# A change to a kernel

A Trainium2 kernel in raw Bass. Each change is traced through the code before it is run; then its result is given, and at the end why.

## The inputs

From the reference program:

~~~python
kernel_name = 'mk_perceiver_d1_seqx_r2_05b1f0'
~~~

The reference program's inputs, by name, type and shape:

~~~text
x: float32 [32, 32, 512]
ctx_1024: float32 [32, 257, 512]
mask_1x1xSxS2_ik0: int32 [1, 1, 32, 257]
L0_xattn_W_q: float32 [512, 512]
L0_xattn_b_q: float32 [512]
L0_xattn_W_k: float32 [512, 512]
L0_xattn_b_k: float32 [512]
L0_xattn_W_v: float32 [512, 512]
L0_xattn_b_v: float32 [512]
L0_xattn_W_o: float32 [512, 512]
L0_xattn_b_o: float32 [512]
L0_attn_Wq: float32 [512, 512]
L0_attn_Wk: float32 [512, 512]
L0_attn_Wv: float32 [512, 512]
L0_attn_Wg: float32 [512, 512]
L0_attn_bg: float32 [512]
L0_attn_Wo: float32 [512, 512]
L0_attn_bo: float32 [512]
L0_attn_ln_gamma: float32 [512]
L0_attn_ln_beta: float32 [512]
L0_ffn_W1: float32 [2048, 512]
L0_ffn_b1: float32 [2048]
L0_ffn_W2: float32 [512, 2048]
L0_ffn_b2: float32 [512]
~~~

## The kernel

This version passes the check below. Parts that the changes do not touch are left out, as marked.

~~~python
from contextlib import ExitStack
import numpy as np
import concourse.bass as bass
from concourse import mybir
ALU = mybir.AluOpType
ACT = mybir.ActivationFunctionType
AX_X = mybir.AxisListType.X
F32 = mybir.dt.float32
F32R = mybir.dt.float32r
BF16 = mybir.dt.bfloat16
I32 = mybir.dt.int32
RADD = bass.bass_isa.ReduceOp.add
P = 128
B, S, D = 32, 32, 512
KEYS = 257
KPAD = KEYS + 1
H, DH = 16, 32
C = D // P
HG = P // DH
T = B * S // P
SPT = P // S
FF = 2048
FC = FF // P
SCALE = float(DH) ** -0.5
MASKED = -(2.0 ** 100)
# ... lines 26 to 30 left out
def build_block(nc, x, ctx_t, last_t, mask, head_mask, ident, decay,
                w_xq, w_xk, w_xv, w_xo, w_q, w_k, w_v, w_g, w_o, w_1, w_2,
                b_xq, b_xk, b_xv, b_xo, b_g, b_o, gamma, beta, b_1, b_2, last_values, out):
    with ExitStack() as stack:
# ... lines 35 to 39 left out
        def sem(name):
            return stack.enter_context(nc.semaphore(name))
        K = 1024
        X = sb("X", [T, D], F32, 0)
        w1q = sb("w1q", [C, FF], BF16, 16 * K)
        w2q = sb("w2q", [FC, D], BF16, 32 * K)
        idf = sb("idf", [P], F32, 48 * K)
        idb = sb("idb", [P], BF16, 48 * K + 512)
# ... lines 48 to 55 left out
        x_norm, t_norm = norm_vectors("x", T), norm_vectors("t", 1)
        r_norm, y_norm = norm_vectors("r", 1), norm_vectors("y", 1)
        eps_ln, eps_retention = vec("eps_ln", [T]), vec("eps_retention", [1])
        minus_half, minus_one = vec("minus_half", [T]), vec("minus_one", [2])
        nmax, rowsum, rrow = vec("nmax", [C]), vec("rowsum", [C]), vec("rrow", [C])
        bxq, bxk, bxv = vec("bxq", [C]), vec("bxk", [C]), vec("bxv", [C])
        carrier = vec("carrier", [8])
        hmask = vec("hmask", [HG])
# ... lines 64 to 67 left out
        lastT = vec("lastT", [C, B])
        U = 51 * K
        assert small_at <= U
        R = U + 80 * K
        END = 229344 - BASE
        wk, wv = pair("wk", [C, D], U), pair("wv", [C, D], U + 16 * K)
        qT = pair("qT", [C, B * S], U + 32 * K)
        OT = sb("OT", [C, B * S], F32, U + 64 * K)
        row_xo = sb("row_xo", [D], F32, U + 64 * K)
        xT, wxq = pair("xT", [C, B * S], R), pair("wxq", [C, D], R + 32 * K)
        stage = [sb(f"stage{i}", [C, D], F32, R + 48 * K + 8 * K * i) for i in range(2)]
        xn = sb("xn", [2, D], F32, R + 64 * K)
        vlast = sb("vlast", [D], F32, R + 68 * K)
        ctxs = [pair("ctx0", [C, KPAD], R), pair("ctx1", [C, KPAD], R + 8256)]
        kT = pair("kT", [C, KPAD], R + 16512)
        at = R + 24768
        vals = sb("vals", [2, 2, D], F32, at)
        qbd = [pair("qbd0", [C, HG, S], at + 8 * K), pair("qbd1", [C, HG, S], at + 12 * K)]
        pT = sb("pT", [2, C, P], F32, at + 16 * K)
        last_part, o_sb = sb("last_part", [C, DH], F32, at + 20 * K), sb("o_sb", [C, DH], F32, at + 20 * K + 512)
        mbias = sb("mbias", [KEYS], F32, at + 22 * K)
        assert at + 22 * K + 4 * KEYS <= R + 48 * K
        at = R + 64 * K
        probs = sb("probs", [C, KEYS], F32, at)
        mask_i = sb("mask_i", [KEYS], I32, at + 6208 + 4128)
        mbias_early = sb("mbias_early", [KEYS], F32, at + 6208 + 4128 + 1056)
        raw = sb("raw", [C, KPAD], F32, at + 6208)
        v_last = [sb(f"v_last{i}", [C, DH], F32, at + 4160 + 512 * i) for i in range(2)]
        assert at + 6208 + 4128 + 1056 + 4 * KEYS <= END
        wxo = pair("wxo", [C, D], U + 48 * K)
        oT = pair("oT", [C, B * S], R)
        wt = {n: pair("w" + n, [C, D], U + 16 * K * m) for m, n in enumerate("qkvgo")}
        dec = sb("dec", [HG, C, P], F32, R + 32 * K)
        row_b1 = sb("row_b1", [FF], F32, R + 40 * K)
        row_gamma, row_beta, row_bg, row_bo, row_b2 = (
            sb(f"row_{n}", [D], F32, R + 64 * K + 2 * K * m) for m, n in enumerate(("gamma", "beta", "bg", "bo", "b2")))
        tn, rT_sb = sb("tn", [D], F32, R), sb("rT_sb", [C, P], F32, R)
        tT = pair("tT", [C, P], R + 2 * K)
        q_sb, k_sb = sb("q_sb", [D], F32, R + 6 * K), sb("k_sb", [D], F32, R + 8 * K)
        tqT, tkT = sb("tqT", [C, P], F32, R + 10 * K), sb("tkT", [C, P], F32, R + 12 * K)
        gT = pair("gT", [C, P], R + 10 * K)
        v_sb, z_sb, th_sb = (sb(n, [D], F32, R + (14 + 2 * m) * K) for m, n in enumerate(("v_sb", "z_sb", "th_sb")))
        s_sb = sb("s_sb", [HG, C, P], F32, R + 20 * K)
        r_sb, y_sb = sb("r_sb", [D], F32, R + 28 * K), sb("y_sb", [D], F32, R + 30 * K)
        h_sb, hq = sb("h_sb", [FF], F32, R + 48 * K), sb("hq", [FF], BF16, R + 56 * K)
        hqT = sb("hqT", [FC, P], BF16, R + 60 * K)
        yq, yqT = sb("yq", [D], BF16, R + 74 * K), sb("yqT", [C, P], BF16, R + 75 * K)
# ... lines 115 to 121 stand in the diff
        x_stats, x_moments, x_veps, x_rstd = sem("x_stats"), sem("x_moments"), sem("x_veps"), sem("x_rstd")
        x_scaled, x_turned, xT_high, xT_low = sem("x_scaled"), sem("x_turned"), sem("xT_high"), sem("xT_low")
        last_projected, last_kept, last_stored = sem("last_projected"), sem("last_kept"), sem("last_stored")
        q_projected, q_high, q_low = sem("q_projected"), sem("q_high"), sem("q_low")
        context_landed, context_high, context_split = sem("context_landed"), sem("context_high"), sem("context_split")
        last_landed, heads_spread = [sem("last0_landed"), sem("last1_landed")], sem("heads_spread")
        keys_projected, keys_high, keys_low = sem("keys_projected"), sem("keys_high"), sem("keys_low")
        values_projected, values_kept = sem("values_projected"), sem("values_kept")
        scores_ready, scores_masked, exps_ready = sem("scores_ready"), sem("scores_masked"), sem("exps_ready")
        sums_inverted, probs_ready = sem("sums_inverted"), sem("probs_ready")
        probs_turned, probs_kept = sem("probs_turned"), sem("probs_kept")
        last_weighed, mixed, mixed_kept = sem("last_weighed"), sem("mixed"), sem("mixed_kept")
        mixed_turned, OT_kept = sem("mixed_turned"), sem("OT_kept")
        ffn_landed = [sem("ffn0_landed"), sem("ffn1_landed")]
        ffn_summed, ffn_step, ffn_scaled = sem("ffn_summed"), sem("ffn_step"), sem("ffn_scaled")
        o_high, o_low, o_projected, o_added = sem("o_high"), sem("o_low"), sem("o_projected"), sem("o_added")
        rows_landed = sem("rows_landed")
        t_stats, t_moments, t_veps, t_rstd = sem("t_stats"), sem("t_moments"), sem("t_veps"), sem("t_rstd")
        t_scaled, t_turned, tT_high, tT_low = sem("t_scaled"), sem("t_turned"), sem("tT_high"), sem("tT_low")
        t_projected, qkv_kept = sem("t_projected"), sem("qkv_kept")
        gates_biased, tanh_ready, gates_ready = sem("gates_biased"), sem("tanh_ready"), sem("gates_ready")
        qk_turned, tqT_kept, tkT_kept = sem("qk_turned"), sem("tqT_kept"), sem("tkT_kept")
        s_ready, s_decayed, retained = sem("s_ready"), sem("s_decayed"), sem("retained")
        rT_kept, r_turned = sem("rT_kept"), sem("r_turned")
        r_stats, r_moments, r_veps, r_rstd = sem("r_stats"), sem("r_moments"), sem("r_veps"), sem("r_rstd")
        r_scaled, r_shifted, r_gated = sem("r_scaled"), sem("r_shifted"), sem("r_gated")
        g_turned, gT_high, gT_low = sem("g_turned"), sem("gT_high"), sem("gT_low")
        r_projected, r_added, t_rebiased = sem("r_projected"), sem("r_added"), sem("t_rebiased")
        y_stats, y_moments, y_veps, y_rstd = sem("y_stats"), sem("y_moments"), sem("y_veps"), sem("y_rstd")
        y_scaled, y_step, y_rounded, y_ready = sem("y_scaled"), sem("y_step"), sem("y_rounded"), sem("y_ready")
        y_turned, yT_kept = sem("y_turned"), sem("yT_kept")
        hidden, h_biased, h_active = sem("hidden"), sem("h_biased"), sem("h_active")
        h_step, h_rounded, h_ready = sem("h_step"), sem("h_rounded"), sem("h_ready")
        h_turned, hT_kept = sem("h_turned"), sem("hT_kept")
        ffn_projected, ffn_biased, out_ready, stored = (
            sem("ffn_projected"), sem("ffn_biased"), sem("out_ready"), sem("stored"))
        block = stack.enter_context(nc.Block())
        def later(n):
            return not isinstance(n, int) or n >= 1
        def hold(dve, place, signal, value):
            dve.wait_ge(signal, value)
            dve.memset(carrier[:, place:place + 1], 0.0)
        def chunked(w):
            return w.rearrange("(c p) n -> p c n", p=P)
        def product(pe, to, left, right):
            for c in range(C):
                for i, j in ((0, 0), (0, 1), (1, 0)):
                    last = pe.matmul(to, left(i, c), right(j, c), start=(c == 0 and i + j == 0),
                                     stop=(c == C - 1 and i == 1))
# ... lines 171 to 177 stand in the diff
        tail_rows = [(dec[:, :, :, :], decay), (row_b1[:, :], b_1.unsqueeze(0).broadcast_to([P, FF]))]
        tail_rows += [(r[:, :], v.unsqueeze(0).broadcast_to([P, D])) for r, v in (
            (row_gamma, gamma), (row_beta, beta), (row_bg, b_g), (row_bo, b_o), (row_b2, b_2))]
        def staged_ready(eng, n):
            eng.wait_ge(stage_landed[n % 2], 16 * (n // 2 + 1))
        QKVG_BANK = (0, 1, 3, 2)
        S_BANK = (5, 6, 3, 1)
        UP_BANK = (5, 6, 3, 4)
        @block.sync
        def _(sp):
            def load_weight(n):
                if n >= 2:
                    sp.wait_ge(weights_low, n - 1)
# ... lines 191 to 198 stand in the diff
            sp.dma_start(raw[:, :, 0:KEYS], ctx_t[:, :, 0, :].rearrange("c p k -> p c k")).then_inc(context_landed, 16)
            sp.wait_ge(last_kept, 1)
            sp.dma_start(last_values, vlast[0:B, :].rearrange("b (j w) -> b j w", j=HG)).then_inc(last_stored, 16)
            sp.wait_ge(last_stored, 16)
            def load_last(b, par):
                sp.dma_start(v_last[par][:, :, :],
                             last_values[bass.ds(b, 1), :, :].rearrange("b j w -> (b j) w").unsqueeze(1).broadcast_to(
                                 [HG, S, C * DH])).then_inc(last_landed[par], 16)
            load_last(0, 0)
            def load(b, par):
                sp.wait_ge(context_split, b)
                sp.dma_start(raw[:, :, 0:KEYS],
                             ctx_t[:, :, bass.ds(b, 1), :].rearrange("c p b k -> p c (b k)")).then_inc(context_landed, 16)
                if later(b - 1):
                    sp.wait_ge(last_weighed, b - 1)
                load_last(b, par)
            load(1, 1)
            with sp.Fori(1, B // 2) as i:
                load(2 * i, 0)
                load(2 * i + 1, 1)
            sp.wait_ge(ffn_step, 24)
            for n in range(3, 5):
                load_weight(n)
            sp.wait_ge(OT_kept, B)
            for dst, src in tail_rows:
                sp.dma_start(dst, src).then_inc(rows_landed, 16)
            for n in range(5, len(staged_weights)):
                load_weight(n)
            with sp.Fori(0, T) as t:
                sp.wait_ge(out_ready, t + 1)
                sp.dma_start(out[bass.ds(t * P, P), :], X[:, bass.ds(t, 1), :].rearrange("p t d -> p (t d)")).then_inc(stored, 16)
# ... lines 230 to 255 stand in the diff
                for m in range(C):
                    if m == 0 and later(b):
                        pe.wait_ge(keys_low, 4 * b)
                    if m in (1, 2) and later(b):
                        pe.wait_ge(values_kept, 2 * b - 2 + m)
                    if m == 3:
                        pe.wait_ge(keys_low, 4 * b + 1)
                    product(pe, bank[m % 3][:, 0:KPAD], lambda i, c: wk[i][:, c, m * P:(m + 1) * P],
                            lambda j, c: ctxs[par][j][:, c, :]).then_inc(keys_projected, 1)
            def project_values(b, par, half):
                pe.wait_ge(keys_low, 4 * b + 2 + half)
                product(pe, bank[1 + half][:, :], lambda i, c: ctxs[par][i][:, c, half * P:(half + 1) * P],
                        lambda j, c: wv[j][:, c, :]).then_inc(values_projected, 1)
            def score(b, par):
# ... lines 270 to 273 left out
                for g in range(C):
                    for i, j in ((0, 0), (0, 1), (1, 0)):
                        last = pe.matmul(bank[4 + g][:, 0:KPAD], qbd[par][i][:, g, :, :].rearrange("p j q -> p (j q)"),
                                         kT[j][:, g, :], start=(i + j == 0), stop=(i == 1))
                    last.then_inc(scores_ready, 1)
            def turn(b):
                pe.wait_ge(probs_ready, 4 * b + 4)
                for half in range(2):
                    for g in range(C):
                        last = pe.transpose(bank[4 + half][:, g * P:(g + 1) * P],
                                            probs[:, g, half * P:(half + 1) * P], idf[:, :])
                    last.then_inc(probs_turned, 1)
            def mix(b, par):
# ... lines 287 to 290 left out
                for g in range(C):
                    for half in range(2):
                        for j in range(HG):
                            h = HG * g + j
                            last = pe.matmul(bank[3][DH * j:DH * (j + 1), g * DH:(g + 1) * DH],
                                             pT[:, half, g, j * S:(j + 1) * S], vals[:, par, half, h * DH:(h + 1) * DH],
                                             start=(half == 0), stop=(half == 1))
                last.then_inc(mixed, 1)
            def turn_mixed(b):
                pe.wait_ge(mixed_kept, b + 1)
                pe.transpose(bank[3][:, P:2 * P], o_sb[:, :, :].rearrange("p g w -> p (g w)"), idf[:, :]).then_inc(mixed_turned, 1)
# ... lines 302 to 314 left out
            with pe.Fori(1, B // 2) as i:
                sequence(2 * i, 0)
                sequence(2 * i + 1, 1)
            turn_mixed(B - 2)
            turn(B - 1)
            mix(B - 1, 1)
            turn_mixed(B - 1)
            pe.wait_ge(weights_low, 4)
            pe.wait_ge(o_low, C)
            for t in range(T):
                if t >= 2:
                    pe.wait_ge(o_added, t - 1)
                product(pe, bank[t % 2][:, :], lambda i, c: oT[i][:, c, t * P:(t + 1) * P],
                        lambda j, c: wxo[j][:, c, :]).then_inc(o_projected, 1)
            pe.wait_ge(o_added, T)
            pe.wait_ge(weights_low, len(staged_weights))
            def turn_tokens(t):
# ... lines 332 to 334 left out
                for c in range(C):
                    last = pe.transpose(bank[2][:, c * P:(c + 1) * P], tn[:, c * P:(c + 1) * P], idf[:, :])
                last.then_inc(t_turned, 1)
            def project_tokens(t, n, ffn=True):
# ... lines 339 to 348 left out
                product(pe, bank[QKVG_BANK[n]][:, :], lambda i, c: tT[i][:, c, :],
                        lambda j, c: wt["qkvg"[n]][j][:, c, :]).then_inc(t_projected, 1)
            def turn_queries_keys(t):
                for n, source in enumerate((q_sb, k_sb)):
                    pe.wait_ge(qkv_kept, 3 * t + 1 + n)
                    for c in range(C):
                        last = pe.transpose(bank[n][:, c * P:(c + 1) * P], source[:, c * P:(c + 1) * P], idf[:, :])
                    last.then_inc(qk_turned, 1)
            def retention_scores(t):
                pe.wait_ge(tqT_kept, t + 1)
                pe.wait_ge(tkT_kept, t + 1)
                for j in range(HG):
                    if j == 2:
                        pe.wait_ge(qkv_kept, 3 * t + 3)
                    rows = slice(DH * j, DH * (j + 1))
# ... lines 364 to 367 left out
            def retain(t, ffn=True):
                if ffn:
                    pe.wait_ge(ffn_biased, t - 1)
                for j in range(HG):
                    pe.wait_ge(s_decayed, 4 * t + j + 1)
                    for g in range(C):
                        h = HG * g + j
# ... lines 375 to 377 left out
            def turn_retained(t):
                pe.wait_ge(rT_kept, t + 1)
                for c in range(C):
                    last = pe.transpose(bank[7][:, c * P:(c + 1) * P], rT_sb[:, c, :], idf[:, :])
                last.then_inc(r_turned, 1)
            def turn_gated(t):
                pe.wait_ge(r_gated, t + 1)
                for c in range(C):
                    last = pe.transpose(bank[2][:, c * P:(c + 1) * P], r_sb[:, c * P:(c + 1) * P], idf[:, :])
                last.then_inc(g_turned, 1)
            def project_gated(t, ffn=True):
# ... lines 389 to 391 left out
                product(pe, bank[4][:, :], lambda i, c: gT[i][:, c, :],
                        lambda j, c: wt["o"][j][:, c, :]).then_inc(r_projected, 1)
            def turn_quantised(t):
                pe.wait_ge(y_ready, t + 1)
                for c in range(C):
                    last = pe.transpose(bank_b[0][:, c * P:(c + 1) * P], yq[:, c * P:(c + 1) * P], idb[:, :])
# ... lines 398 to 405 left out
            def turn_hidden(t):
                for half in range(2):
                    pe.wait_ge(h_ready, 2 * t + 1 + half)
                    for c in range(FC // 2):
                        f = half * FC // 2 + c
                        last = pe.transpose(bank_b[5 + half][:, c * P:(c + 1) * P], hq[:, f * P:(f + 1) * P], idb[:, :])
# ... lines 412 to 445 left out
                    feed_up(t - 1, (0, 1))
                if front:
                    turn_retained(t)
                if back:
                    feed_up(t - 1, (2, 3))
            turn_tokens(0)
            tail(0, back=False, down=False)
            tail(1, down=False)
            with pe.Fori(2, T - 1) as t:
                tail(t)
            tail(T - 1, more=False)
            tail(T, front=False, more=False)
# ... lines 458 to 484 stand in the diff
                               bias=bxk[:, m:m + 1]).then_inc(keys_high, 1)
            def exponentiate(b, g):
                act.wait_ge(scores_masked, 4 * b + g + 1)
                act.activation(probs[:, g, :], probs[:, g, :], ACT.Exp, bias=nmax[:, g:g + 1], scale=-1.0,
                               accum_out=rowsum[:, g:g + 1]).then_inc(exps_ready, 1)
            def keep_values(b, par, half):
                act.wait_ge(values_projected, 2 * b + half + 1)
                act.activation(vals[:, par, half, :], bank[1 + half][:, :], ACT.Copy).then_inc(values_kept, 1)
            def keep_turned(b):
                for half in range(2):
                    act.wait_ge(probs_turned, 2 * b + half + 1)
                    act.activation(pT[:, half, :, :], bank[4 + half][:, :].rearrange("p (g n) -> p g n", g=C), ACT.Copy).then_inc(probs_kept, 1)
            def keep_output(b):
                act.wait_ge(mixed_turned, b + 1)
                act.activation(OT[:, :, bass.ds(b * S, S)], bank[3][:, P:2 * P].rearrange("p (j q) -> p j q", j=HG),
                               ACT.Copy).then_inc(OT_kept, 1)
# ... lines 501 to 528 left out
            with act.Fori(C + 1, B // 2) as i:
                sequence(2 * i, 0)
                sequence(2 * i + 1, 1)
            keep_output(B - 2)
            for g in range(C):
                exponentiate(B - 1, g)
            act.wait_ge(q_low, 2 * C)
            act.wait_ge(heads_spread, 2 * B)
            split_weight(3)
            keep_turned(B - 1)
            keep_output(B - 1)
            act.wait_ge(OT_kept, B)
            for g in range(C):
                act.activation(oT[0][:, g, :], OT[:, g, :], ACT.Identity, bias=bxv[:, g:g + 1]).then_inc(o_high, 1)
            for n in range(4, len(staged_weights)):
# ... lines 544 to 547 left out
                split_weight(n)
            def tokens_high(t):
                act.wait_ge(t_turned, t + 1)
                act.activation(tT[0][:, :, :], bank[2][:, :].rearrange("p (c n) -> p c n", c=C), ACT.Copy).then_inc(tT_high, 1)
            def keep_projected(t, n):
                act.wait_ge(t_projected, 4 * t + n + 1)
                act.activation((q_sb, k_sb, v_sb)[n][:, :], bank[QKVG_BANK[n]][:, :], ACT.Copy).then_inc(qkv_kept, 1)
            def keep_queries_keys(t):
                for n, (to, kept) in enumerate(((tqT, tqT_kept), (tkT, tkT_kept))):
                    act.wait_ge(qk_turned, 2 * t + n + 1)
                    act.activation(to[:, :, :], bank[n][:, :].rearrange("p (c n) -> p c n", c=C), ACT.Copy).then_inc(kept, 1)
            def activate_hidden(t):
                for n in range(4):
                    act.wait_ge(h_biased, 4 * t + n + 1)
                    part = h_sb[:, n * 512:(n + 1) * 512]
                    act.activation(part, part, ACT.Gelu).then_inc(h_active, 1)
            def tail(t, front=True, back=True, down=True, more=True):
# ... lines 565 to 569 left out
                if back:
                    act.wait_ge(g_turned, t)
                    act.activation(gT[0][:, :, :], bank[2][:, :].rearrange("p (c n) -> p c n", c=C), ACT.Copy,
# ... lines 573 to 575 left out
                if down:
                    for half in range(2):
                        act.wait_ge(h_turned, 2 * (t - 2) + half + 1)
                        act.activation(hqT[:, half * FC // 2:(half + 1) * FC // 2, :],
                                       bank_b[5 + half][:, :].rearrange("p (c n) -> p c n", n=P), ACT.Copy).then_inc(hT_kept, 1)
# ... lines 581 to 586 left out
                if back:
                    act.wait_ge(y_turned, t)
                    act.activation(yqT[:, :, :], bank_b[0][:, 0:D].rearrange("p (c n) -> p c n", c=C), ACT.Copy).then_inc(yT_kept, 1)
                if front:
                    act.wait_ge(retained, t + 1)
                    act.activation(rT_sb[:, :, :], bank[7][:, :].rearrange("p (g n) -> p g n", g=C), ACT.Copy).then_inc(rT_kept, 1)
# ... lines 593 to 597 left out
            tail(T - 1, more=False)
            tail(T, front=False, more=False)
            tail(T + 1, front=False, back=False, more=False)
        @block.gpsimd
        def _(pool):
            pool.memset(minus_half[:, :], -0.5).then_inc(exponents_set, 1)
            pool.memset(minus_one[:, :], -1.0).then_inc(exponents_set, 1)
            pool.memset(eps_ln[:, :], ATT_EPS).then_inc(exponents_set, 1)
            pool.memset(eps_retention[:, :], RET_EPS).then_inc(exponents_set, 1)
            pool.wait_ge(exponents_set, 4)
            def invert_deviation(norm, eps, n, n_moments, moments, veps, rstd, t):
                _, mom, ve, rs = norm
                pool.wait_ge(moments, n_moments)
# ... lines 611 to 617 stand in the diff
                               ALU.add).then_inc(residual_biased, 1)
            pool.wait_ge(q_low, 2 * C)
            def spread_heads(b, par):
                if later(b - 1):
                    pool.wait_ge(scores_ready, 4 * (b - 1))
                for i in range(2):
                    source = qT[i][:, :, bass.ds(b * S, S)].bitcast(F32).unsqueeze(2).broadcast_to([P, C, HG, S])
                    pool.tensor_tensor(qbd[par][i][:, :, :, :], source,
                                       hmask[:, :].unsqueeze(1).unsqueeze(3).broadcast_to([P, C, HG, S]),
                                       ALU.mult).then_inc(heads_spread, 1)
            w1_chunks = [w_1[c * P:(c + 1) * P, :] for c in range(C)]
            w2_chunks = [w_2[c * 512:(c + 1) * 512, :].rearrange("(f p) d -> p f d", p=P) for c in range(C)]
            chunks = (w1_chunks + w2_chunks) * 2
# ... lines 631 to 639 left out
            def scale_weights():
                steps = (
# ... lines 642 to 644 left out
                    lambda: pool.tensor_scalar(w_scale[:, :], w_total[:, :], 1.0 / (FF * D), QUANT_EPS, ALU.mult, ALU.max),
# ... lines 646 to 649 left out
            def quantise_chunk(n, between):
                m = n - 8
                chunk_ready(n)
                at = flat[n % 2]
                to = w1q[:, m, :] if m < C else w2q[:, 4 * (m - C):4 * (m - C + 1), :].rearrange("p f d -> p (f d)")
                pool.tensor_scalar(at, at, w_inv[:, m // C:m // C + 1], ROUND, ALU.mult, ALU.add).then_inc(ffn_step, 1)
                pool.wait_ge(ffn_step, 3 * m + 1)
                pool.tensor_scalar(at, at, ROUND, 1.0, ALU.subtract, ALU.min).then_inc(ffn_step, 1)
                pool.wait_ge(ffn_step, 3 * m + 2)
                between()
                pool.tensor_scalar(to, at, -1.0, None, ALU.max).then_inc(ffn_step, 1)
                pool.wait_ge(ffn_step, 3 * m + 3)
                if n + 2 < 16:
                    load_chunk(n + 2)
# ... lines 664 to 669 stand in the diff
                spread_heads(2 + n, n % 2)
                pass_chunk(n)
            scale_weights()
            for n in range(8, 16):
                spread_heads(2 * n - 6, 0)
                quantise_chunk(n, lambda: spread_heads(2 * n - 5, 1))
            with pool.Fori(13, B // 2) as i:
                spread_heads(2 * i, 0)
                spread_heads(2 * i + 1, 1)
            def add_bias(t):
                pool.wait_ge(t_scaled, t + 1)
                at = X[:, bass.ds(t, 1), :].rearrange("p t d -> p (t d)")
                pool.tensor_tensor(at, at, row_bo[:, :], ALU.add).then_inc(t_rebiased, 1)
            def deviations(t):
                invert_deviation(t_norm, eps_ln, 1, t + 2, t_moments, t_veps, t_rstd, t + 1)
                add_bias(t + 1)
                invert_deviation(y_norm, eps_ln, 1, t, y_moments, y_veps, y_rstd, t - 1)
                invert_deviation(r_norm, eps_retention, 1, t + 1, r_moments, r_veps, r_rstd, t)
            invert_deviation(t_norm, eps_ln, 1, 1, t_moments, t_veps, t_rstd, 0)
            pool.wait_ge(rows_landed, 16 * len(tail_rows))
            add_bias(0)
            invert_deviation(t_norm, eps_ln, 1, 2, t_moments, t_veps, t_rstd, 1)
            add_bias(1)
            invert_deviation(r_norm, eps_retention, 1, 1, r_moments, r_veps, r_rstd, 0)
            with pool.Fori(1, T - 1) as t:
                deviations(t)
            invert_deviation(y_norm, eps_ln, 1, T - 1, y_moments, y_veps, y_rstd, T - 2)
            invert_deviation(r_norm, eps_retention, 1, T, r_moments, r_veps, r_rstd, T - 1)
            invert_deviation(y_norm, eps_ln, 1, T, y_moments, y_veps, y_rstd, T - 1)
        @block.vector
        def _(dve):
            def split_weight(n):
                dve.wait_ge(weights_high, n + 1)
# ... lines 703 to 742 stand in the diff
            def split_context(b, par):
                dve.wait_ge(context_landed, 16 * b + 16)
                if later(b - 1):
                    dve.wait_ge(values_projected, 2 * (b - 1))
                high, low = ctxs[par]
                dve.tensor_copy(high[:, :, :], raw[:, :, :]).then_inc(context_high, 1)
                dve.wait_ge(context_high, b + 1)
                dve.tensor_tensor(low[:, :, :], raw[:, :, :], high[:, :, :].bitcast(F32),
                                  ALU.subtract).then_inc(context_split, 1)
            def mask_scores(b, g):
                if g == 0 and later(b):
                    hold(dve, 5, last_weighed, b)
                hold(dve, g, scores_ready, 4 * b + g + 1)
                dve.tensor_tensor_reduce(out=probs[:, g, :], in0=bank[4 + g][:, 0:KEYS], in1=mbias[:, :], scale=-SCALE,
                                         scalar=BIG, op0=ALU.add, op1=ALU.min,
                                         accum_out=nmax[:, g:g + 1]).then_inc(scores_masked, 1)
            def keep_keys_low(b, m):
                dve.wait_ge(keys_high, 4 * b + m + 1)
                dve.scalar_tensor_tensor(out=kT[1][:, m, :], in0=bank[m % 3][:, 0:KPAD], scalar=bxk[:, m:m + 1],
                                         in1=kT[0][:, m, :].bitcast(F32), op0=ALU.add, op1=ALU.subtract).then_inc(keys_low, 1)
            def invert_sums(b, pair_):
                dve.wait_ge(exps_ready, 4 * b + 2 * pair_ + 2)
                part = slice(2 * pair_, 2 * pair_ + 2)
                dve.reciprocal(rrow[:, part], rowsum[:, part]).then_inc(sums_inverted, 1)
            def normalise(b, g):
                dve.wait_ge(sums_inverted, 2 * b + g // 2 + 1)
                dve.tensor_scalar(probs[:, g, :], probs[:, g, :], rrow[:, g:g + 1], None, ALU.mult).then_inc(probs_ready, 1)
            def weigh_last(b, par, nth):
# ... lines 771 to 774 left out
                dve.tensor_tensor(last_part[:, :, :], v_last[par][:, :, :],
                                  probs[:, :, KEYS - 1:KEYS].broadcast_to([P, C, DH]), ALU.mult).then_inc(last_weighed, 1)
# ... lines 777 to 812 left out
            with dve.Fori(1, B // 2 - 1) as i:
                sequence(2 * i, 0, i)
                sequence(2 * i + 1, 1, i)
            sequence(B - 2, 0, B // 2 - 1)
            sequence(B - 1, 1, B // 2 - 1, more=False)
            for g in range(C):
                mask_scores(B - 1, g)
            softmax(B - 1)
            split_weight(3)
            weigh_last(B - 1, 1, B // 2 - 1)
            keep_mixed(B - 1)
            for g in range(C):
                dve.wait_ge(o_high, g + 1)
                dve.scalar_tensor_tensor(out=oT[1][:, g, :], in0=OT[:, g, :], scalar=bxv[:, g:g + 1],
                                         in1=oT[0][:, g, :].bitcast(F32), op0=ALU.add, op1=ALU.subtract).then_inc(o_low, 1)
            split_weight(4)
            for t in range(T):
                dve.wait_ge(o_projected, t + 1)
                dve.tensor_tensor(X[:, t, :], X[:, t, :], bank[t % 2][:, :], ALU.add).then_inc(o_added, 1)
                if t in (2, 4):
                    split_weight(5 + (t - 2) // 2)
            split_weight(7)
            split_weight(8)
            dve.wait_ge(rows_landed, 16 * len(tail_rows))
            dve.wait_ge(o_added, T)
            def tile(t):
                return X[:, bass.ds(t, 1), :].rearrange("p t d -> p (t d)")
            def moments_of(source, norm, stats, moments, n, place):
                dve.bn_stats(norm[0][:, 0, :], source).then_inc(stats, 1)
                hold(dve, place, stats, n)
                dve.bn_aggr(norm[1][:, 0, :], norm[0][:, 0, :]).then_inc(moments, 1)
            def normalise_tokens(t):
                moments_of(tile(t), t_norm, t_stats, t_moments, t + 1, 4)
                dve.wait_ge(t_rstd, t + 1)
                dve.tensor_scalar(tn[:, :], tile(t), t_norm[1][:, 0, 0:1], t_norm[3][:, 0:1],
                                  ALU.subtract, ALU.mult).then_inc(t_scaled, 1)
            def tokens_low(t):
                dve.wait_ge(tT_high, t + 1)
                dve.tensor_tensor(tT[1][:, :, :], bank[2][:, :].rearrange("p (c n) -> p c n", c=C),
                                  tT[0][:, :, :].bitcast(F32), ALU.subtract).then_inc(tT_low, 1)
            def quantiser(scales, step, n, weight):
                dve.wait_ge(step, 4 * n + 1)
                dve.tensor_scalar(scales[:, 1:2], scales[:, 0:1], QUANT_EPS, 1.0 / QB, ALU.max, ALU.mult).then_inc(step, 1)
                dve.wait_ge(step, 4 * n + 2)
                dve.reciprocal(scales[:, 2:3], scales[:, 1:2]).then_inc(step, 1)
                dve.tensor_scalar(scales[:, 3:4], scales[:, 1:2], w_scale[:, weight:weight + 1], None, ALU.mult).then_inc(step, 1)
                dve.wait_ge(step, 4 * n + 4)
            def quantise_tokens(t, between=None):
# ... lines 861 to 864 left out
                dve.tensor_scalar(y_sb[:, :], tile(t), y_norm[1][:, 0, 0:1], y_norm[3][:, 0:1],
                                  ALU.subtract, ALU.mult).then_inc(y_scaled, 1)
# ... lines 867 to 869 left out
                dve.tensor_scalar(y_sb[:, :], y_sb[:, :], y_quant[:, 2:3], ROUND, ALU.mult, ALU.add).then_inc(y_rounded, 1)
                dve.wait_ge(y_rounded, t + 1)
                dve.tensor_scalar(yq[:, :], y_sb[:, :], ROUND, QB, ALU.subtract, ALU.min).then_inc(y_ready, 1)
            def bias_hidden(t, n):
                part = slice(n * 512, (n + 1) * 512)
                dve.wait_ge(hidden, 4 * t + n + 1)
                dve.scalar_tensor_tensor(out=h_sb[:, part], in0=bank[UP_BANK[n]][:, :], scalar=y_quant[:, 3:4],
                                         in1=row_b1[:, part], op0=ALU.mult, op1=ALU.add).then_inc(h_biased, 1)
# ... lines 878 to 880 left out
            def finish_gate(t):
                dve.wait_ge(tanh_ready, t + 1)
                dve.scalar_tensor_tensor(out=z_sb[:, :], in0=th_sb[:, :], scalar=1.0, in1=z_sb[:, :],
                                         op0=ALU.add, op1=ALU.mult).then_inc(gates_ready, 1)
            def decay_scores(t):
                for j in range(HG):
                    dve.wait_ge(s_ready, 4 * t + j + 1)
                    dve.tensor_tensor(s_sb[:, j, :, :], bank[S_BANK[j]][:, :].rearrange("p (c n) -> p c n", c=C),
                                      dec[:, j, :, :], ALU.mult).then_inc(s_decayed, 1)
# ... lines 890 to 893 left out
            def quantise_hidden(t, half):
                part = slice(half * FF // 2, (half + 1) * FF // 2)
                dve.tensor_scalar(h_sb[:, part], h_sb[:, part], h_quant[:, 2:3], ROUND, ALU.mult, ALU.add).then_inc(h_rounded, 1)
                dve.wait_ge(h_rounded, 2 * t + half + 1)
                dve.tensor_scalar(hq[:, part], h_sb[:, part], ROUND, QB, ALU.subtract, ALU.min).then_inc(h_ready, 1)
            def scale_retained(t):
# ... lines 900 to 902 left out
                dve.scalar_tensor_tensor(out=r_sb[:, :], in0=bank[7][:, :], scalar=r_norm[1][:, 0, 0:1],
                                         in1=row_gamma[:, :], op0=ALU.subtract, op1=ALU.mult).then_inc(r_scaled, 1)
            def gate_retained(t):
                dve.wait_ge(r_rstd, t + 1)
                dve.wait_ge(r_scaled, t + 1)
                dve.scalar_tensor_tensor(out=r_sb[:, :], in0=r_sb[:, :], scalar=r_norm[3][:, 0:1],
                                         in1=row_beta[:, :], op0=ALU.mult, op1=ALU.add).then_inc(r_shifted, 1)
                dve.wait_ge(r_shifted, t + 1)
                dve.wait_ge(gates_ready, t + 1)
                dve.tensor_tensor(r_sb[:, :], r_sb[:, :], z_sb[:, :], ALU.mult).then_inc(r_gated, 1)
            def add_forward(t):
                part = h_sb[:, 0:D]
                dve.wait_ge(ffn_projected, t + 1)
                dve.scalar_tensor_tensor(out=part, in0=bank[7][:, :], scalar=h_quant[:, 3:4],
                                         in1=row_b2[:, :], op0=ALU.mult, op1=ALU.add).then_inc(ffn_biased, 1)
                dve.wait_ge(ffn_biased, t + 1)
                dve.tensor_tensor(tile(t), tile(t), part, ALU.add).then_inc(out_ready, 1)
                dve.wait_ge(out_ready, t + 1)
            def gated_low(t):
                dve.wait_ge(gT_high, t + 1)
                dve.scalar_tensor_tensor(out=gT[1][:, :, :], in0=bank[2][:, :].rearrange("p (c n) -> p c n", c=C),
                                         scalar=0.5, in1=gT[0][:, :, :].bitcast(F32), op0=ALU.mult,
                                         op1=ALU.subtract).then_inc(gT_low, 1)
# ... lines 926 to 969 left out
def shape_constants():
    ident = np.eye(P, dtype=np.float32)
    head_mask = np.repeat(np.eye(HG, dtype=np.float32), DH, axis=0)
# ... lines 973 to 976 left out
    decay = decay.reshape(C, HG, P, P).transpose(2, 1, 0, 3)
    return ident, head_mask, np.ascontiguousarray(decay.astype(np.float32))
def layout(inputs):
    f = {n: np.asarray(a) for n, a in inputs.items()}
    ident, head_mask, decay = shape_constants()
    ctx = f["ctx_1024"]
    def by_place(a):
        return a.reshape(C, HG, DH, -1).transpose(1, 0, 2, 3).reshape(D, -1)
    turned = ctx.transpose(2, 0, 1).reshape(C, P, B, KEYS)
    arrays = {
        "x": f["x"].reshape(B * S, D), "ctx_t": turned, "last_t": turned[:, :, :, KEYS - 1],
        "mask": f["mask_1x1xSxS2_ik0"].reshape(S, KEYS), "head_mask": head_mask, "ident": ident, "decay": decay,
# ... lines 989 to 991 left out
        "b_xq": f["L0_xattn_b_q"].reshape(C, P).T, "b_xk": f["L0_xattn_b_k"].reshape(C, P).T,
        "b_xv": by_place(f["L0_xattn_b_v"]).reshape(C, P).T, "b_xo": f["L0_xattn_b_o"], "b_g": f["L0_attn_bg"],
# ... lines 994 to 997 left out
def kernel(**inputs):
# ... lines 999 to 1004 left out
    last_values = nc.dram_tensor("last_values", (B, HG, C * DH), F32, kind="Internal").ap()
    out = nc.dram_tensor("out", (B * S, D), F32, kind="ExternalOutput").ap()
    build_block(nc, last_values=last_values, out=out, **args)
    r = run_bass_kernel_spmd(nc, [{f"in_{n}": a for n, a in arrays.items()}], core_ids=[0])
    return r.results[0]["out"].reshape(B, S, D)
~~~

## The check

Each version is built for the chip and then run in the instruction-level simulator with its race detector on. The run must end, and the outputs must be finite and agree with the reference within bounds. A version can fail by a data race, a semaphore race, a deadlock, NaN or inf, wrong values, a read of memory that it has not written, or a refusal by the build. The simulator fills memory that was never written with NaN and refuses most reads of bytes that still belong to an earlier tile.

## Change 1, to the kernel above

~~~diff
--- before.py
+++ after.py
@@ -115,7 +115,8 @@
         assert R + 76 * K <= END
         bank = [stack.enter_context(nc.psum_tensor(f"bank{i}", [P, 512], F32)) for i in range(8)]
         bank_b = {i: bank[i][:, :].bitcast(BF16) for i in (0, 5, 6)}
-        x_landed, small_landed = sem("x_landed"), sem("small_landed")
+        x_landed, ident_landed, small_landed = (
+            [sem(f"x{k}_landed") for k in range(T // 2)], sem("ident_landed"), sem("small_landed"))
         stage_landed = [sem("stage0_landed"), sem("stage1_landed")]
         weights_high, weights_low = sem("weights_high"), sem("weights_low")
         inputs_set, exponents_set, residual_biased = sem("inputs_set"), sem("exponents_set"), sem("residual_biased")
@@ -171,7 +172,7 @@
             return last
         staged_weights = [(w_xq, wxq), (w_xk, wk), (w_xv, wv), (w_xo, wxo)] + [
             (w, wt[n]) for w, n in ((w_q, "q"), (w_k, "k"), (w_v, "v"), (w_g, "g"), (w_o, "o"))]
-        small = [(idf[:, :], ident), (bxq[:, :], b_xq), (bxk[:, :], b_xk), (bxv[:, :], b_xv),
+        small = [(bxq[:, :], b_xq), (bxk[:, :], b_xk), (bxv[:, :], b_xv),
                  (hmask[:, :], head_mask), (lastT[:, :, :], last_t.rearrange("c p b -> p c b")),
                  (row_xo[:, :], b_xo.unsqueeze(0).broadcast_to([P, D]))]
         small += [(mask_i[S * j:S * (j + 1), :], mask) for j in range(HG)]
@@ -191,8 +192,14 @@
                     if n == 4:
                         sp.wait_ge(last_projected, 1)
                 sp.dma_start(stage[n % 2][:, :, :], chunked(staged_weights[n][0])).then_inc(stage_landed[n % 2], 16)
-            sp.dma_start(X[:, :, :], x.rearrange("(t p) d -> p t d", p=P)).then_inc(x_landed, 16)
+            def load_tokens(k):
+                part = slice(2 * k, 2 * k + 2)
+                sp.dma_start(X[:, part, :], x.rearrange("(t p) d -> p t d", p=P)[:, part, :]).then_inc(x_landed[k], 16)
+            load_tokens(0)
+            load_tokens(1)
             load_weight(0)
+            load_tokens(2)
+            load_tokens(3)
             load_weight(1)
             load_weight(2)
             sp.wait_ge(inputs_set, 2)
@@ -230,26 +237,39 @@
             sp.wait_ge(stored, 16 * T)
         @block.tensor
         def _(pe):
-            pe.wait_ge(small_landed, 16 * len(small))
-            for t in range(T):
+            def turn_x(t):
                 pe.wait_ge(x_scaled, t + 1)
                 if t >= 2:
                     pe.wait_ge(xT_low, t - 1)
                 for c in range(C):
                     last = pe.transpose(bank[t % 2][:, c * P:(c + 1) * P], xn[:, t % 2, c * P:(c + 1) * P], idf[:, :])
                 last.then_inc(x_turned, 1)
+            def project_queries(n):
+                half, g = n // C, n % C
+                if g == 0:
+                    pe.wait_ge(xT_low, (half + 1) * C)
+                if n >= C:
+                    pe.wait_ge(q_low, n - C + 1)
+                product(pe, bank[4 + n % 4][:, :], lambda i, c: wxq[i][:, c, g * P:(g + 1) * P],
+                        lambda j, c: xT[j][:, c, half * 512:(half + 1) * 512]).then_inc(q_projected, 1)
+            pe.wait_ge(ident_landed, 16)
+            for t in range(C):
+                turn_x(t)
+            pe.wait_ge(weights_low, 1)
+            for k in range(2):
+                project_queries(2 * k)
+                project_queries(2 * k + 1)
+                turn_x(4 + 2 * k)
+                turn_x(5 + 2 * k)
+            pe.wait_ge(small_landed, 16 * len(small))
+            project_queries(4)
+            project_queries(5)
             staged_ready(pe, 2)
             for c in range(C):
                 last = pe.matmul(bank[2][0:B, :], lastT[:, c, :], stage[0][:, c, :], start=(c == 0), stop=(c == C - 1))
             last.then_inc(last_projected, 1)
-            pe.wait_ge(weights_low, 1)
-            pe.wait_ge(xT_low, T)
-            for n in range(2 * C):
-                half, g = n // C, n % C
-                if n >= C:
-                    pe.wait_ge(q_low, n - C + 1)
-                product(pe, bank[4 + n % 4][:, :], lambda i, c: wxq[i][:, c, g * P:(g + 1) * P],
-                        lambda j, c: xT[j][:, c, half * 512:(half + 1) * 512]).then_inc(q_projected, 1)
+            project_queries(6)
+            project_queries(7)
             pe.wait_ge(weights_low, 3)
             def project_keys(b, par):
                 pe.wait_ge(context_split, b + 1)
@@ -458,27 +478,40 @@
             tail(T + 1, front=False, back=False, more=False)
         @block.scalar
         def _(act):
+            act.dma_start(idf[:, :], ident).then_inc(ident_landed, 16)
             for dst, src in small:
                 act.dma_start(dst, src).then_inc(small_landed, 16)
             def split_weight(n):
                 staged_ready(act, n)
                 act.activation(staged_weights[n][1][0][:, :, :], stage[n % 2][:, :, :], ACT.Copy).then_inc(weights_high, 1)
-            split_weight(0)
-            split_weight(1)
-            act.wait_ge(small_landed, 16 * len(small))
-            for t in range(T):
+            def x_high(t):
                 act.wait_ge(x_turned, t + 1)
                 act.activation(xT[0][:, :, t * P:(t + 1) * P], bank[t % 2][:, :].rearrange("p (c n) -> p c n", c=C),
                                ACT.Copy).then_inc(xT_high, 1)
+            def queries_high(n):
+                half, g = n // C, n % C
+                act.wait_ge(q_projected, n + 1)
+                act.activation(qT[0][:, g, half * 512:(half + 1) * 512], bank[4 + n % 4][:, :], ACT.Identity,
+                               bias=bxq[:, g:g + 1]).then_inc(q_high, 1)
+            for t in range(C):
+                x_high(t)
+                if t == 1:
+                    split_weight(0)
+            act.wait_ge(small_landed, 16 * len(small))
+            for k in range(2):
+                queries_high(2 * k)
+                queries_high(2 * k + 1)
+                x_high(4 + 2 * k)
+                x_high(5 + 2 * k)
+            split_weight(1)
+            queries_high(4)
+            queries_high(5)
             split_weight(2)
             act.wait_ge(last_projected, 1)
             act.activation(vlast[0:B, :].rearrange("b (j g w) -> b g j w", j=HG, g=C),
                            bank[2][0:B, :].rearrange("b (g j w) -> b g j w", g=C, j=HG), ACT.Copy).then_inc(last_kept, 1)
-            for n in range(2 * C):
-                half, g = n // C, n % C
-                act.wait_ge(q_projected, n + 1)
-                act.activation(qT[0][:, g, half * 512:(half + 1) * 512], bank[4 + n % 4][:, :], ACT.Identity,
-                               bias=bxq[:, g:g + 1]).then_inc(q_high, 1)
+            queries_high(6)
+            queries_high(7)
             def keep_keys(b, m):
                 act.wait_ge(keys_projected, 4 * b + m + 1)
                 act.activation(kT[0][:, m, :], bank[m % 3][:, 0:KPAD], ACT.Identity,
@@ -611,7 +644,9 @@
                 pool.tensor_tensor(ve[:, 0:n], mom[:, 0:n, 1], eps[:, 0:n], ALU.add).then_inc(veps, 1)
                 pool.wait_ge(veps, t + 1)
                 pool.tensor_tensor(rs[:, 0:n], ve[:, 0:n], minus_half[:, 0:n], ALU.pow).then_inc(rstd, 1)
-            invert_deviation(x_norm, eps_ln, T, T, x_moments, x_veps, x_rstd, 0)
+            for k in range(T // 2):
+                part = [v[:, 2 * k:2 * k + 2] for v in x_norm]
+                invert_deviation(part, eps_ln, 2, 2 * k + 2, x_moments, x_veps, x_rstd, k)
             pool.wait_ge(small_landed, 16 * len(small))
             pool.wait_ge(x_scaled, T)
             pool.tensor_tensor(X[:, :, :], X[:, :, :], row_xo[:, :].unsqueeze(1).broadcast_to([P, T, D]),
@@ -664,6 +699,7 @@
             spread_heads(0, 0)
             spread_heads(1, 1)
             pool.wait_ge(weights_low, 3)
+            pool.wait_ge(last_projected, 1)
             load_chunk(0)
             load_chunk(1)
             for n in range(8):
@@ -703,40 +739,67 @@
                 high, low = staged_weights[n][1]
                 dve.tensor_tensor(low[:, :, :], stage[n % 2][:, :, :], high[:, :, :].bitcast(F32),
                                   ALU.subtract).then_inc(weights_low, 1)
-            dve.memset(raw[:, :, KEYS:KPAD], 0.0).then_inc(inputs_set, 1)
-            dve.wait_ge(small_landed, 16 * len(small))
-            dve.tensor_scalar(mbias_early[:, :], mask_i[:, :], 0, MASKED, ALU.is_equal, ALU.mult).then_inc(inputs_set, 1)
-            dve.tensor_copy(idb[:, :], idf[:, :]).then_inc(inputs_set, 1)
-            dve.wait_ge(x_landed, 16)
-            for t in range(T):
-                dve.bn_stats(x_norm[0][:, t, :], X[:, t, :]).then_inc(x_stats, 1)
-            for t in range(T):
-                dve.wait_ge(x_stats, t + 1)
-                dve.bn_aggr(x_norm[1][:, t, :], x_norm[0][:, t, :]).then_inc(x_moments, 1)
-            split_weight(0)
-            dve.wait_ge(x_moments, T)
-            dve.wait_ge(x_rstd, 1)
-            def turned_low(t):
+            def measure_x(k):
+                dve.wait_ge(x_landed[k], 16)
+                for t in (2 * k, 2 * k + 1):
+                    dve.bn_stats(x_norm[0][:, t, :], X[:, t, :]).then_inc(x_stats, 1)
+                for t in (2 * k, 2 * k + 1):
+                    dve.wait_ge(x_stats, t + 1)
+                    dve.bn_aggr(x_norm[1][:, t, :], x_norm[0][:, t, :]).then_inc(x_moments, 1)
+            def scale_x(t):
+                dve.wait_ge(x_rstd, t // 2 + 1)
+                dve.wait_ge(x_moments, t + 1)
+                if t >= 2:
+                    dve.wait_ge(x_turned, t - 1)
+                dve.tensor_scalar(xn[:, t % 2, :], X[:, t, :], x_norm[1][:, t, 0:1], x_norm[3][:, t:t + 1],
+                                  ALU.subtract, ALU.mult).then_inc(x_scaled, 1)
+            def x_low(t):
                 dve.wait_ge(xT_high, t + 1)
                 part = (slice(None), slice(None), slice(t * P, (t + 1) * P))
                 dve.tensor_tensor(xT[1][part], bank[t % 2][:, :].rearrange("p (c n) -> p c n", c=C),
                                   xT[0][part].bitcast(F32), ALU.subtract).then_inc(xT_low, 1)
-            for t in range(T):
-                if t >= 2:
-                    dve.wait_ge(x_turned, t - 1)
-                dve.tensor_scalar(xn[:, t % 2, :], X[:, t, :], x_norm[1][:, t, 0:1], x_norm[3][:, t:t + 1],
-                                  ALU.subtract, ALU.mult).then_inc(x_scaled, 1)
-                if t >= 1:
-                    turned_low(t - 1)
-            turned_low(T - 1)
-            split_weight(1)
-            split_weight(2)
-            for n in range(2 * C):
+            def queries_low(n):
                 half, g = n // C, n % C
                 dve.wait_ge(q_high, n + 1)
                 part = (slice(None), g, slice(half * 512, (half + 1) * 512))
                 dve.scalar_tensor_tensor(out=qT[1][part], in0=bank[4 + n % 4][:, :], scalar=bxq[:, g:g + 1],
                                          in1=qT[0][part].bitcast(F32), op0=ALU.add, op1=ALU.subtract).then_inc(q_low, 1)
+            dve.memset(raw[:, :, KEYS:KPAD], 0.0).then_inc(inputs_set, 1)
+            measure_x(0)
+            scale_x(0)
+            measure_x(1)
+            scale_x(1)
+            x_low(0)
+            scale_x(2)
+            x_low(1)
+            split_weight(0)
+            scale_x(3)
+            x_low(2)
+            x_low(3)
+            dve.wait_ge(small_landed, 16 * len(small))
+            dve.wait_ge(ident_landed, 16)
+            dve.tensor_scalar(mbias_early[:, :], mask_i[:, :], 0, MASKED, ALU.is_equal, ALU.mult).then_inc(inputs_set, 1)
+            dve.tensor_copy(idb[:, :], idf[:, :]).then_inc(inputs_set, 1)
+            measure_x(2)
+            measure_x(3)
+            scale_x(4)
+            scale_x(5)
+            queries_low(0)
+            queries_low(1)
+            x_low(4)
+            scale_x(6)
+            x_low(5)
+            scale_x(7)
+            queries_low(2)
+            queries_low(3)
+            x_low(6)
+            x_low(7)
+            split_weight(1)
+            queries_low(4)
+            queries_low(5)
+            split_weight(2)
+            queries_low(6)
+            queries_low(7)
             dve.tensor_copy(mbias[:, :], mbias_early[:, :]).then_inc(inputs_set, 1)
             dve.wait_ge(inputs_set, 4)
             dve.wait_ge(residual_biased, 1)
~~~

### Trace

1. Hunks in order.
- Semaphores: `x_landed` becomes four, `ident_landed` is new.
- `small` loses the `idf` entry.
- SP: X loads in four two-tile parts, interleaved with weights 0 and 1.
- PE: `turn_x` (banks 0/1, `xn`) is interleaved with `project_queries` (banks 4..7). The last-row matmul (bank 2, `stage[0]`) moves between queries 5 and 6.
- ACT: `idf` DMA, then `x_high`, `queries_high` and `split_weight` reordered.
- Pool: `invert_deviation` in four pairs, plus a wait on `last_projected`.
- DVE: `measure_x`, `scale_x`, `x_low`, `queries_low` and splits reordered.

2. X loads. Does each wait name one DMA? Part k writes X tiles 2k and 2k+1 and increments `x_landed[k]` once by 16. `dve.wait_ge(x_landed[k], 16)` asks for the full count. The Trainium skill's DMA page warns against two in-flight DMAs on one semaphore, and no pair shares one here. Pool's write of all X waits `x_scaled` T. DVE reaches `scale_x(7)` only after all four landings, so that write is ordered.

3. Identity. `idf` is written by `act.dma_start(idf...)`. PE waits `ident_landed` 16 before the first transpose, and DVE waits on it before `tensor_copy(idb, idf)`. All waits on `small_landed` use `16 * len(small)`, which shrinks with the list. `bxq` readers: ACT waits small before `queries_high(0)`, DVE before `queries_low(0)`. `lastT` reader: PE waits small before query 4, hence before the matmul.

4. Pairs on Pool. `part` has four views, matching `_, mom, ve, rs`. For k=0: waits `x_moments` 2, `veps` 1, gives `x_rstd` 1. For k=3: waits 8, 4, gives 4. `mom[:, 0:2, 1]` selects tiles 2k, 2k+1. `scale_x(t)` waits `x_rstd` t//2+1 and `x_moments` t+1: t=0 gives 1, 1; t=5 gives 3, 6; t=7 gives 4, 8. The `bn_aggr` for t waits `x_stats` t+1, so the same-engine read after write has its semaphore.

5. Does the interleaving deadlock? First part:
- DVE scales 0 and 1. PE turns 0 and 1. ACT does `x_high` 0 and 1, then split 0.
- `x_low(0)` needs `xT_high` 1, `scale_x(2)` needs `x_turned` 1, `x_low(1)` needs `xT_high` 2. Split 0 needs `weights_high` 1, given after stage 0 lands.
- PE `turn_x(2)` needs `x_scaled` 3 and `xT_low` 1. `turn_x(3)` needs 4 and 2. Both exist before `x_low(2)`, which follows `scale_x(3)`.

6. Middle part. PE query 0 needs `weights_low` 1 and `xT_low` 4; both are met before DVE's `measure_x(2)`. DVE gives `x_scaled` 5 and 6 (`x_turned` 3 and 4 are met), then waits `q_high` 1, 2. ACT gives these from queries 0, 1. PE turns 4 (`x_scaled` 5, `xT_low` 3) and 5 (6, 4). DVE `x_low(4)`, `scale_x(6)` (`x_turned` 5), `x_low(5)`, `scale_x(7)` (`x_turned` 6) follow. Queries 2 and 3 have no further need, and ACT reaches them after `x_high(5)`. PE turns 6 (`x_scaled` 7, `xT_low` 5) and 7 (8, 6); `x_low(6)` and `x_low(7)` follow.

7. Last part. ACT split 1 needs `stage_landed[1]` 16, with no wait in SP before that load. PE queries 4 and 5 need `xT_low` 8 and `q_low` 1, 2: met. SP's `load_weight(2)` needs `weights_low` 1: met. ACT split 2 follows `queries_high(5)`, and DVE split 2 follows `queries_low(5)`. PE's matmul needs `stage_landed[0]` 32, ACT then waits `last_projected`, and PE queries 6 and 7 need `q_low` 3, 4. No cycle remains. SP's `inputs_set` 2 is given by DVE after `x_low(3)`, which needs nothing SP issues later.

8. PSUM banks. `turn_x(t)` rewrites bank t%2 after `xT_low` t-1, so both readers of t-2 have finished; `x_low` waits for `x_high`, so the two readers never meet. Query n≥4 rewrites bank 4+n%4 after `q_low` n-3, the low copy of n-4. Queries and turns use disjoint banks.

9. Bank 2 has lost its old order: earlier every `queries_high` followed the `vlast` copy, so PE's `q_low` 4 covered it. Now `q_low` 4 precedes that copy. Can `project_keys(0)`, m=2, write bank 2 while ACT reads it? PE must pass `pe.wait_ge(context_split, b + 1)`. `split_context` runs on DVE after `queries_low(6)`, which waits `q_high` 7. ACT issues `queries_high(6)` after the `vlast` copy and its queue is strict FIFO. The order holds through that longer chain.

10. SBUF hazards. `xn[t%2]` is rewritten after `x_turned` t-1, which is the transpose of t-2. ACT and DVE write xT columns 512 and up while PE reads columns 0:512 in queries 2 and 3: disjoint elements. Query 4 waits `xT_low` 8. `xn` spans R+64K to R+68K; `raw`, `mask_i` and `mbias_early` start above R+70K, and `vlast` is at R+68K, so early writes miss live data. `mbias` (R+47296) lies over `wxq`, but its copy follows `queries_low(7)`, which implies all eight products. `ctxs` over xT waits likewise.

11. Stage reuse. `load_weight(2)` overwrites stage 0 after `weights_low` 1, which covers both split readers. The PE reader of stage 0 ends at `last_projected`; Pool waits on that explicitly before `load_chunk(0)`, besides `q_low` 8. The `weights_low` order remains 0, 1, 2.

12. The `vlast` and `probs` ranges meet in 16 bytes (`probs` is 4112 bytes from R+64K). The wait protecting the store's read is partly in left-out lines of the DVE sequence. SP still issues `load(1, 1)` after `last_stored`, and this diff does not alter that side.

13. Semaphores. The diff adds four to roughly 116, below the 256 stated by the Trainium skill's overview. Each changed semaphore has one incrementing engine or one DMA, apart from `small_landed`, waited at its full total. No new operand type appears; Pool touches only SBUF.

14. Weighing: no fault emerges. The riskiest new access is the bank 2 rewrite by `project_keys(0)` after the moved `vlast` copy. It is closed by `dve.wait_ge(q_high, n + 1)` at n=6 ahead of `context_split`. The forecast is a pass.

Verdict before the run: it passes the check (chance of passing: 86 in 100).

### Result

The version passed the check.

## Why change 1 passed

A near version failed with a data race:

~~~text
RaceCondition: Single-core race (core 0)
WRITE(stage0_103) without proper synchronization with prior op READ(stage0_103) which is PE instruction #129, but this WRITE is only synchronized with PE instructions through #128. The current op is SDMA packets on SWDGE queue 0 (qPoolDynamic) engines 0,1,2,3,4,5,6,7,8,9,10,11,12,13,14,15 (#0 on engine 0).
Prior Instruction I-427 :  PE Matmult wait:S[stage0_landed]>=32 out=[dt.float32@bank2_set:[[512, 32], [1, 512]]] in=[dt.float32@stage0_103_set:[[2048, 128], [1, 512]], dt.float32@lastT_90_set:[[128, 128], [1, 32]]] start_tensor_calc=True stop_tensor_calc=False tile_size=(128, 32) tile_position=(0, 0) 
[cut]
~~~

From that version to this one:

~~~diff
--- before.py
+++ after.py
@@ -263,10 +263,12 @@
                 turn_x(5 + 2 * k)
             pe.wait_ge(small_landed, 16 * len(small))
-            for n in range(C, 2 * C):
-                project_queries(n)
+            project_queries(4)
+            project_queries(5)
             staged_ready(pe, 2)
             for c in range(C):
                 last = pe.matmul(bank[2][0:B, :], lastT[:, c, :], stage[0][:, c, :], start=(c == 0), stop=(c == C - 1))
             last.then_inc(last_projected, 1)
+            project_queries(6)
+            project_queries(7)
             pe.wait_ge(weights_low, 3)
             def project_keys(b, par):
@@ -503,11 +505,12 @@
                 x_high(5 + 2 * k)
             split_weight(1)
-            for n in range(C, 2 * C):
-                if n == 6:
-                    split_weight(2)
-                queries_high(n)
+            queries_high(4)
+            queries_high(5)
+            split_weight(2)
             act.wait_ge(last_projected, 1)
             act.activation(vlast[0:B, :].rearrange("b (j g w) -> b g j w", j=HG, g=C),
                            bank[2][0:B, :].rearrange("b (g j w) -> b g j w", g=C, j=HG), ACT.Copy).then_inc(last_kept, 1)
+            queries_high(6)
+            queries_high(7)
             def keep_keys(b, m):
                 act.wait_ge(keys_projected, 4 * b + m + 1)
@@ -697,4 +700,5 @@
             spread_heads(1, 1)
             pool.wait_ge(weights_low, 3)
+            pool.wait_ge(last_projected, 1)
             load_chunk(0)
             load_chunk(1)
~~~

The moved last-row matmul is the fragile place: it reads `stage[0]`, and Pool's `load_chunk(0)` later overwrites it.

In the near version PE ran queries 4 to 7 before that matmul, so Pool's `q_low` 8 and `weights_low` 3 covered PE only up to the last query. The message says this: the read is PE #129, `start_tensor_calc=True` into bank 2, the write is an SDMA packet on `qPoolDynamic`, synchronized "through #128".

Here two things order it. `pool.wait_ge(last_projected, 1)` names the matmul. Also, with `project_queries(6)` behind the matmul, `q_low` 8 implies it, since the Trainium skill's tensor page says matmuls complete in program order.

Bank 2 is the second place. `project_keys(0)` has no bank wait at m=2. ACT now copies bank 2 to `vlast` before `queries_high(6)`, and DVE's `queries_low(6)` waits for that before the first `context_split`. In the near version the copy followed `queries_high(7)`, so that chain missed it; a race there is likely, but not run. The Pool wait alone would not order that pair.

The rule comes from the message and the code: a semaphore covers only what precedes its increment.

On a chip. No chip run of this version is shown, and a pass in the simulator leaves that open.

The trace in hindsight. The forecast was right. Steps 9 and 11 decided it, closing bank 2 and `stage[0]` with the right lines. In step 13, "The diff adds four to roughly 116" is false: the printed declarations give 112 before and 116 after. Step 12 rested partly on left-out DVE lines. The clean run settles, for the simulator, its doubt over `vlast` and `probs`.

To carry over. When a reader of a shared buffer is moved later in an engine's order, recheck each overwriter whose wait covered it only through a neighbouring instruction, for the staging buffer and for the PSUM bank alike.
